# A change to a kernel

A Trainium2 kernel in Tile. Each change is traced through the code before it is run; then its result is given, and at the end why.

## The inputs

From the reference program:

~~~python
kernel_name = 'mk_macaron_d2_jaxref_r8_f7df9a'
~~~

The reference program's inputs, by name, type and shape:

~~~text
L0_attn_x: float32 [2, 1024, 256]
L0_attn_ln1_g: float32 [256]
L0_attn_ln1_b: float32 [256]
L0_attn_ln2_g: float32 [256]
L0_attn_ln2_b: float32 [256]
L0_attn_tm_decay: float32 [256]
L0_attn_tm_first: float32 [256]
L0_attn_tm_mk: float32 [1, 1, 256]
L0_attn_tm_mv: float32 [1, 1, 256]
L0_attn_tm_mr: float32 [1, 1, 256]
L0_attn_Wk: float32 [256, 256]
L0_attn_Wv: float32 [256, 256]
L0_attn_Wr: float32 [256, 256]
L0_attn_Wo: float32 [256, 256]
L0_attn_cm_mk: float32 [1, 1, 256]
L0_attn_cm_mr: float32 [1, 1, 256]
L0_attn_Wkey: float32 [1024, 256]
L0_attn_Wval: float32 [256, 1024]
L0_attn_Wcr: float32 [256, 256]
L0_ffn_gate_w: float32 [256, 8]
L0_ffn_w_gate: float32 [8, 256, 176]
L0_ffn_w_up: float32 [8, 256, 176]
L0_ffn_w_down: float32 [8, 176, 256]
L0_ffn_sw_gate: float32 [256, 352]
L0_ffn_sw_up: float32 [256, 352]
L0_ffn_sw_down: float32 [352, 256]
L1_attn_W_in: float32 [768, 256]
L1_attn_b_in: float32 [768]
L1_attn_W_out: float32 [256, 256]
L1_attn_b_out: float32 [256]
L1_ffn_gate_w: float32 [256, 32]
L1_ffn_wg: float32 [32, 256, 96]
L1_ffn_wu: float32 [32, 256, 96]
L1_ffn_wd: float32 [32, 96, 256]
L1_ffn_sg: float32 [256, 192]
L1_ffn_su: float32 [256, 192]
L1_ffn_sd: float32 [192, 256]
~~~

## The kernel

This version passes the check below. Parts that the changes do not touch are left out, as marked.

~~~python
from contextlib import ExitStack
import concourse.bass as bass
import concourse.tile as tile
from concourse import mybir
from concourse._compat import with_exitstack
from concourse.masks import make_identity, make_upper_triangular
F32 = mybir.dt.float32
I32 = mybir.dt.int32
AF = mybir.ActivationFunctionType
ALU = mybir.AluOpType
AX = mybir.AxisListType
P = 128
D = 256
DC = D // P
BATCH, SEQ = 2, 1024
NTOK = BATCH * SEQ
NT = NTOK // P
BT = 4
TB = BT * P
NB = NTOK // TB
TPB = SEQ // P
EPS = 1e-5
ROT = D // 2
FF = 4 * D
MOE = {
# ... lines 26 to 33 stand in the diff
    ctx.enter_context(tc.block(schedule_with_timeline_sim=True))
    const = ctx.enter_context(tc.tile_pool(name="const", bufs=1))
    xpool = ctx.enter_context(tc.tile_pool(name="x", bufs=1))
    work = ctx.enter_context(tc.tile_pool(name="work", bufs=2))
    small = ctx.enter_context(tc.tile_pool(name="small", bufs=2))
    back = ctx.enter_context(tc.tile_pool(name="back", bufs=2))
    psum = ctx.enter_context(
        tc.tile_pool(name="psum", bufs=2, space=bass.MemoryType.PSUM)
    )
    def bank(tag, name):
        return psum.tile([P, TB], F32, tag=tag, name=name)
    ident = const.tile([P, P], F32, name="ident")
    make_identity(nc, ident)
    eps = const.tile([P, 1], F32, name="eps")
    nc.gpsimd.memset(eps, EPS)
    ones = const.tile([P, 1], F32, name="ones")
    nc.gpsimd.memset(ones, 1.0)
    SYNC = mybir.DependencyInfo(mybir.DependencyClass.Sync, mybir.DependencyReason.DATA)
    numbers_i = const.tile([P, NT], I32, name="numbers_i")
# ... lines 53 to 68 stand in the diff
        x.append(xt)
    def load_x(b):
        for t in range(BT * b, BT * b + BT):
            nc.sync.dma_start(out=x[t], in_=a["x"][t * P : (t + 1) * P, :])
    def load_square(pool, name):
        rows, cols = a[name].shape
# ... lines 75 to 93 stand in the diff
            nc.tensor.transpose(
                pt[:, i * P : (i + 1) * P], src[i][:, c * P : (c + 1) * P], ident
            )
        return pt
    def quad(pool, tag, name, bufs=None):
        t = pool.tile([P, BT, D], F32, tag=tag, name=name, bufs=bufs)
        return [t[:, i, :] for i in range(BT)]
    def route(w, lg, name, taken=None, comb=None):
        E, K = w["E"], w["K"]
        S = E + 8 - K
# ... lines 104 to 106 left out
        if K == 2:
# ... lines 108 to 113 left out
            tot = small.tile([P, BT], F32, tag="tot", name=f"tot_{name}")
# ... lines 115 to 125 left out
        rest = small.tile([P, BT, S], F32, tag="rest", name=f"rest_{name}")
        for i in range(BT):
            nc.vector.match_replace(rest[:, i, :], m8[:, i, :], s[:, i, :], -2.0)
        if taken is None:
            taken = small.tile([P, BT, E], F32, tag="taken", name=f"taken_{name}")
        nc.vector.tensor_scalar(taken, rest[:, :, 0:E], -1.5, None, ALU.is_lt)
        if comb is None:
            comb = small.tile([P, BT, E], F32, tag="comb", name=f"comb_{name}")
        nc.vector.tensor_tensor(comb, sc, taken, ALU.mult)
        if K == 2:
            nc.vector.tensor_scalar(comb, comb, 0.5, None, ALU.mult)
# ... lines 137 to 145 stand in the diff
        return comb
    def sparse_tiles(pool, layer):
        m = MOE[layer]
        E, H = m["E"], m["H"]
        C = -(-H // P)
        HP = H // C
        SH = 2 * H
        SU = -(-4 * H // TB)
# ... lines 154 to 157 left out
        return dict(
            m,
            C=C,
            HP=HP,
# ... lines 162 to 168 stand in the diff
            router=pool.tile([P, DC, E], F32, name=f"{layer}router"),
        )
    def load_sparse(w, layer, down_pool, pieces, after_first=None):
        nc.sync.dma_start(
            out=w["router"], in_=a[f"{layer}_router"].rearrange("(c p) e -> p c e", p=P)
        )
        SH, SU, H, E = w["SH"], w["SU"], w["H"], w["E"]
        if down_pool is not None:
            w["down"] = down_pool.tile([w["HP"], E, w["C"], D], F32, name=f"{layer}down")
# ... lines 178 to 192 left out
        for lo in range(0, E, step):
# ... lines 194 to 212 left out
    def fill_slots(xs, n, behind=None):
        zero = const.tile([P, D], F32, tag="zero", name=f"zero_{n}")
        nc.gpsimd.memset(zero, 0.0)
        d = nc.sync.dma_start(
            out=xs.rearrange("(n p) d -> p n d", p=P),
            in_=zero.unsqueeze(1).to_broadcast([P, n, D]),
        )
# ... lines 220 to 344 stand in the diff
                        d.ins, group=f"slots_{name}", reason="a slot is one pair's"
                    )
# ... lines 347 to 372 stand in the diff
        def gates(dst, pg, width, sub):
            g = work.tile([P, width], F32, tag="g", name=f"g_{sub}", bufs=4)
            nc.scalar.activation(g, pg[:, 0:width], AF.Silu)
# ... lines 376 to 389 stand in the diff
                    )
                gates(h[:, u * W : (u + 1) * W], pg, W, f"{name}_{t}_{u}")
            return h
        def turn(h, pieces, sub):
            pt = bank("pt", f"ph_{sub}")
            n = len(pieces)
            hT = work.tile([P, n, P], F32, tag="hT", name=f"hT_{sub}", bufs=3)
            for k, (r, m) in enumerate(pieces):
                nc.tensor.transpose(pt[0:m, k * P : (k + 1) * P], h[:, r : r + m], ident)
            lo = 0
            while lo < n:
                hi = lo
                while hi < n and pieces[hi][1] == pieces[lo][1]:
                    hi += 1
                m = pieces[lo][1]
                nc.scalar.copy(
                    hT[0:m, lo:hi, :].rearrange("p k t -> p (k t)"), pt[0:m, lo * P : hi * P]
# ... lines 407 to 419 stand in the diff
                    hT = hTs.pop(t)
                    py = bank("py", f"py_{name}_{t}")[:, 0:D]
                    for k, (r, m) in enumerate(rows):
                        nc.tensor.matmul(
                            py,
                            hT[0:m, k, :],
                            w["sdown"][0:m, k, :],
# ... lines 427 to 437 stand in the diff
            xbs[b] = xb
        def features(b):
            xb = xbs.pop(b)
            px = bank("pb", f"px_{name}_{b}")
            for c in range(DC):
                nc.tensor.transpose(
                    px[:, c * P : (c + 1) * P], xb[:, c * P : (c + 1) * P], ident
                )
            xbT = moe.tile([P, DC, P], F32, tag="xbT", name=f"xbT_{name}_{b}", bufs=2)
# ... lines 447 to 454 left out
        def inner(b):
            if b == 0:
                look_up(0)
            xbT = xbTs.pop(b)
# ... lines 459 to 473 left out
        def outward(b):
            hT, e = bhT.pop(b), ws.pop(b)
            py = bank("py", f"py_{name}_b{b}")[:, 0:D]
            for k in range(C):
                nc.tensor.matmul(
                    py,
                    hT[0:HP, k, :],
                    w["down"][:, bass.ds(e, 1), k, :].rearrange("p e d -> p (e d)"),
                    start=(k == 0),
                    stop=(k == C - 1),
                )
            yb = moe.tile([P, D], F32, tag="yb", name=f"yb_{name}_{b}", bufs=3)
            nc.vector.tensor_copy(yb, py)
            d = nc.sync.dma_start(out=ys[b * P : (b + 1) * P, :], in_=yb)
            stored.append(d.ins)
# ... lines 489 to 495 stand in the diff
                in_=ys[0 : n * P, :],
                in_offset=bass.IndirectOffsetOnAxis(ap=idx[:, t, k : k + 1], axis=0),
            )
            for s in stored[0:n]:
                tc.add_manual_dep(d.ins, s.name, SYNC, reason="the blocks are done")
# ... lines 501 to 560 stand in the diff
        for v in ("ln1_g", "ln1_b", "ln2_g", "ln2_b", "tm_first", "tm_mk", "tm_mv", "tm_mr", "cm_mk", "cm_mr"):
            t = pool.tile([P, DC], F32, name=f"v_{v}")
            with nc.allow_non_contiguous_dma(reason="256 numbers, once"):
                nc.sync.dma_start(out=t, in_=a[v].rearrange("(c p) -> p c", p=P))
            rw[v] = t
            if "_m" in v:
                u = pool.tile([P, DC], F32, name=f"u_{v}")
                nc.vector.tensor_scalar(u, t, -1.0, 1.0, ALU.mult, ALU.add)
# ... lines 569 to 571 left out
    def shifted(src, g, bias, tag, b, before, name):
# ... lines 573 to 579 left out
        for c in range(DC):
            nc.scalar.activation(
# ... lines 582 to 584 left out
                bias=bias[:, c : c + 1],
                scale=g[:, c : c + 1],
# ... lines 587 to 617 left out
    held = {}
    def time_mix_job(b):
        name = f"tm_{b}"
        xb = x[BT * b : BT * b + BT]
        def prep():
            xl = quad(rw["pool"], "xl", f"xl_{name}", bufs=3)
# ... lines 624 to 627 left out
        def main():
# ... lines 629 to 633 left out
            for oc in range(DC):
                pk = bank("pa", f"pk_{name}_{oc}")
                pv = bank("pb", f"pv_{name}_{oc}")
                pr = bank("py", f"pr_{name}_{oc}")
# ... lines 638 to 654 left out
            for i in range(BT):
                po = bank("py", f"po_{name}_{i}")[:, 0:D]
# ... lines 657 to 660 left out
    def channel_mix_job(b):
        name = f"cm_{b}"
        xb = x[BT * b : BT * b + BT]
        def prep():
            before = held[("h2", b - 1)] if b * TB % SEQ else None
# ... lines 666 to 669 left out
                nc.gpsimd.tensor_tensor(xb[i], xb[i], held["xl", b][i], ALU.add)
        def main():
# ... lines 672 to 682 left out
            for i in range(BT):
                pr = bank("pb", f"pcr_{name}_{i}")[:, 0:D]
# ... lines 685 to 689 left out
                nc.vector.tensor_tensor(sr, sr, pv, ALU.mult)
                nc.gpsimd.tensor_tensor(xb[i], xb[i], sr, ALU.add)
                yield
        return prep, main
    at = {}
    def load_attention(pool):
        at["WinT"] = load_square(pool, "WinT")
        at["WoutT"] = load_square(pool, "WoutT")
# ... lines 698 to 722 stand in the diff
                for c in range(DC):
                    nc.tensor.matmul(
                        ps,
                        xT[:, c, t * P : (t + 1) * P],
                        at["WinT"][:, c, cols],
# ... lines 728 to 769 stand in the diff
                    pt[:, c * P : (c + 1) * P], qk[:, 0, c * P : (c + 1) * P], ident
                )
            nc.scalar.copy(
# ... lines 773 to 825 stand in the diff
    w0 = sparse_tiles(l0_pool, "L0")
    def rest_of_x():
        for b in range(1, NB):
            load_x(b)
        fill_slots(xs["L0"], moe_blocks(MOE["L0"]))
    load_sparse(w0, "L0", l0_pool, 4, after_first=rest_of_x)
    rwkv = [time_mix_job(0)]
    for b in range(1, NB):
        rwkv += [time_mix_job(b), channel_mix_job(b - 1)]
# ... lines 835 to 896 stand in the diff
    from concourse.bass_utils import run_bass_kernel_spmd
    i = {k: np.asarray(v) for k, v in inputs.items()}
    f32 = np.float32
    def experts(w):
        return w.transpose(1, 0, 2).reshape(w.shape[1], -1)
    arrays = {"x": i["L0_attn_x"].reshape(NTOK, D)}
    for layer, src, (g, u, d, sg, su, sd) in (
        ("L0", "L0_ffn_", ("w_gate", "w_up", "w_down", "sw_gate", "sw_up", "sw_down")),
# ... lines 905 to 937 left out
~~~

## The check

Each version is built for the chip and then run in the instruction-level simulator with its race detector on. The run must end, and the outputs must be finite and agree with the reference within bounds. A version can fail by a data race, a semaphore race, a deadlock, NaN or inf, wrong values, a read of memory that it has not written, or a refusal by the build. The simulator fills memory that was never written with NaN and refuses most reads of bytes that still belong to an earlier tile. Tile gives a tile its slot at its first write; tiles of one tag take their slots in the order in which the code first writes them, while other ready work may be reordered; a deadlock over slots is found when the kernel is built. The race detector takes semaphore waits and drains, with what follows from them, as order. Queue order serves between TensorE's matmuls and transposes, except in the row-tile case below; on another engine it does not order a compute instruction's write after an earlier compute instruction's read, whatever the distance. It also counts as data races, when nothing orders them, two engines on one PSUM bank and 32-partition quadrant, reads included; two matmuls from different row tiles of one tiling mode into one bank and quadrant; and two Pool instructions in which different Q7 cores both read or both write the same 16 partitions, the cores being counted from each operand's start partition. A wait on an engine's compute instruction covers its earlier compute instructions. Most reads of SBUF or PSUM bytes last written under another tensor's name are refused, padding included.

## Change 1, to the kernel above

~~~diff
--- before.py
+++ after.py
@@ -26,8 +26,8 @@
     "L0": dict(E=8, K=2, H=176),
     "L1": dict(E=32, K=6, H=96),
 }
-def moe_blocks(m):
-    return (NTOK * m["K"] + m["E"] * (P - 1)) // P
+def moe_blocks(m, tiles=NT):
+    return (tiles * P * m["K"] + m["E"] * (P - 1)) // P
 @with_exitstack
 def macaron_kernel(ctx: ExitStack, tc: tile.TileContext, a: dict, out: bass.AP):
     nc = tc.nc
@@ -53,16 +53,26 @@
     nc.gpsimd.iota(numbers_i, pattern=[[1, NT]], base=0, channel_multiplier=0)
     numbers = const.tile([P, NT], F32, name="numbers")
     nc.vector.tensor_copy(numbers, numbers_i)
-    row_i = const.tile([P, 1], I32, name="row_i")
-    nc.gpsimd.iota(row_i, pattern=[[0, 1]], base=0, channel_multiplier=1)
-    row = const.tile([P, 1], F32, name="row")
-    nc.vector.tensor_copy(row, row_i)
     steps128 = const.tile([P, NT], F32, name="steps128")
     nc.vector.tensor_scalar(steps128, numbers, float(P), None, ALU.mult)
     before = const.tile([P, P], F32, name="before")
     make_upper_triangular(nc, before, 1.0, diag=False)
     every = const.tile([P, P], F32, name="every")
     nc.gpsimd.memset(every, 1.0)
+    before128 = const.tile([P, 32], F32, name="before128")
+    nc.vector.tensor_scalar(before128, before[:, 0:32], float(P), None, ALU.mult)
+    upto128 = const.tile([P, 32], F32, name="upto128")
+    nc.vector.scalar_tensor_tensor(
+        upto128, ident[:, 0:32], float(P), before128, ALU.mult, ALU.add
+    )
+    behind128 = const.tile([P, 32], F32, name="behind128")
+    nc.vector.tensor_scalar(behind128, upto128, -1.0, float(P), ALU.mult, ALU.add)
+    row_of_i = const.tile([P, P], I32, name="row_of_i")
+    nc.gpsimd.iota(row_of_i, pattern=[[1, P]], base=0, channel_multiplier=0)
+    row_of = const.tile([P, P], F32, name="row_of")
+    nc.vector.tensor_copy(row_of, row_of_i)
+    row128 = const.tile([P, P], F32, name="row128")
+    nc.vector.tensor_scalar(row128, row_of, float(P), None, ALU.mult)
     x = []
     for t in range(NT):
         xt = xpool.tile([P, D], F32, name=f"x{t}")
@@ -75,19 +85,30 @@
         w = pool.tile([P, rows // P, cols], F32, name=f"w_{name}")
         nc.sync.dma_start(out=w, in_=a[name].rearrange("(c p) o -> p c o", p=P))
         return w
-    def normalize(src, dst, n, name):
-        mv = small.tile([P, n, 2], F32, tag="mv", name=f"mv_{name}")
+    def statistics(src, n, name):
+        mv = small.tile([P, n, 2], F32, tag="mv", name=f"mv_{name}", bufs=4)
         for i in range(n):
             st = small.tile([P, 6], F32, tag="st", name=f"st_{name}_{i}", bufs=4)
             nc.vector.bn_stats(st, src[i])
             nc.vector.bn_aggr(mv[:, i, :], st)
-        rstd = small.tile([P, n], F32, tag="rstd", name=f"rstd_{name}")
+        rstd = small.tile([P, n], F32, tag="rstd", name=f"rstd_{name}", bufs=4)
         nc.scalar.activation(rstd, mv[:, :, 1], AF.Sqrt, bias=eps)
         nc.vector.reciprocal(rstd, rstd)
+        shift = small.tile([P, n], F32, tag="shift", name=f"shift_{name}", bufs=4)
+        nc.vector.scalar_tensor_tensor(shift, mv[:, :, 0], -1.0, rstd, ALU.mult, ALU.mult)
+        return rstd, shift
+    def normalize(src, dst, n, name):
+        rstd, shift = statistics(src, n, name)
         for i in range(n):
-            nc.vector.tensor_scalar(
-                dst[i], src[i], mv[:, i, 0:1], rstd[:, i : i + 1], ALU.subtract, ALU.mult
-            )
+            if i % 2:
+                nc.scalar.activation(
+                    dst[i], src[i], AF.Identity, bias=shift[:, i : i + 1], scale=rstd[:, i : i + 1]
+                )
+            else:
+                nc.vector.tensor_scalar(
+                    dst[i], src[i], rstd[:, i : i + 1], shift[:, i : i + 1], ALU.mult, ALU.add
+                )
+        return rstd, shift
     def transposed(src, c, name):
         pt = bank("pt", f"pt_{name}_{c}")
         for i in range(BT):
@@ -137,9 +158,8 @@
         else:
             tot = small.tile([P, BT], F32, tag="tot", name=f"tot_{name}")
             nc.vector.tensor_reduce(tot, comb, AX.X, ALU.add)
-            nc.vector.tensor_scalar(tot, tot, 1e-20, None, ALU.add)
+            nc.vector.tensor_scalar(tot, tot, 1e-20, 2.0, ALU.add, ALU.mult)
             nc.vector.reciprocal(tot, tot)
-            nc.vector.tensor_scalar(tot, tot, 0.5, None, ALU.mult)
             nc.vector.tensor_tensor(
                 comb, comb, tot.unsqueeze(2).to_broadcast([P, BT, E]), ALU.mult
             )
@@ -162,7 +182,6 @@
             SH=SH,
             SU=SU,
             rows=rows,
-            blocks=moe_blocks(m),
             gu=pool.tile([P, DC, E, 2, H], F32, name=f"{layer}gu"),
             sgu=pool.tile([P, DC, SU, 2, SH // SU], F32, name=f"{layer}sgu"),
             sdown=pool.tile([P, SC, D], F32, name=f"{layer}sdown"),
@@ -220,125 +239,135 @@
         if behind is not None:
             tc.add_manual_dep(d.ins, behind.name, SYNC, reason="not beside the blocks' loads")
     HT = NT // 2
+    QK = 3
     WHO = 4
-    def sparse_moe(layer, w, nth, xs, ys, moe, last=False):
-        name = f"{layer}_{nth}"
-        E, K, H, C, HP, NBLK = (w[k] for k in ("E", "K", "H", "C", "HP", "blocks"))
+    XB = 5
+    def sparse_moe(layer, w, name, first_tile, tiles, xs, ys, moe, last=False):
+        E, K, H, C, HP = (w[k] for k in ("E", "K", "H", "C", "HP"))
         SH, SU, rows = w["SH"], w["SU"], w["rows"]
-        first = (HT * P * K + E * (P - 1)) // P
-        xs, ys = xs[0 : NBLK * P, :], ys[0 : NBLK * P, :]
-        taken = moe.tile([P, NT, E], F32, tag="taken", name=f"taken_{name}")
-        comb = moe.tile([P, NT, E], F32, tag="comb", name=f"comb_{name}")
-        past = moe.tile([P, NT + 1, E], F32, tag="past", name=f"past_{name}")
-        slot = moe.tile([P, NT, E], F32, tag="slot", name=f"slot_{name}")
-        top = back.tile([P, NT, 8], F32, tag="top", name=f"top_{name}", bufs=2)
-        idx = back.tile([P, NT, K], I32, tag="idx", name=f"idx_{name}", bufs=2)
-        wk = back.tile([P, NT, K], F32, tag="wk", name=f"wk_{name}", bufs=2)
+        NBLK = moe_blocks(w, tiles)
+        GT = tiles // 2
+        first = moe_blocks(w, GT)
+        xo = x[first_tile : first_tile + tiles]
+        taken = moe.tile([P, tiles, E], F32, tag="taken", name=f"taken_{name}", bufs=2)
+        comb = moe.tile([P, tiles, E], F32, tag="comb", name=f"comb_{name}", bufs=2)
+        slot = moe.tile([P, tiles, E], F32, tag="slot", name=f"slot_{name}", bufs=2)
+        top = back.tile([P, tiles, 8], F32, tag="top", name=f"top_{name}", bufs=2)
+        idx = back.tile([P, tiles, K], I32, tag="idx", name=f"idx_{name}", bufs=2)
+        wk = back.tile([P, tiles, K], F32, tag="wk", name=f"wk_{name}", bufs=2)
         who = moe.tile([P, P], I32, tag="who", name=f"who_{name}", bufs=2)
-        ends = moe.tile([P, 2, E], F32, tag="ends", name=f"ends_{name}")
-        xn = [moe.tile([P, HT, D], F32, tag="xn", name=f"xn_{name}_{h}", bufs=2) for h in range(2)]
-        xT = [
-            moe.tile([P, DC, HT * P], F32, tag="xT", name=f"xTs_{name}_{h}", bufs=2)
-            for h in range(2)
-        ]
-        scattered, stored, far = [], [], {}
+        xn, xT = {}, {}
+        scattered, stored, open_ = [], [], {}
+        def places(t):
+            h, i = divmod(t, HT)
+            if h not in xn:
+                xn[h] = moe.tile([P, HT, D], F32, tag="xn", name=f"xn_{name}_{h}", bufs=2)
+                xT[h] = moe.tile([P, DC, SEQ], F32, tag="xT", name=f"xTs_{name}_{h}", bufs=2)
+            return xn[h], xT[h], i
         def prep(b):
             sub = f"{name}_{b}"
-            h, o = divmod(BT * b, HT)
             ts = slice(BT * b, BT * b + BT)
-            xb = [xn[h][:, o + i, :] for i in range(BT)]
-            normalize(x[ts], xb, BT, sub)
+            xb, xbT, o = places(BT * b)
+            xb = [xb[:, o + i, :] for i in range(BT)]
+            normalize(xo[ts], xb, BT, sub)
             for c in range(DC):
-                nc.scalar.copy(xT[h][:, c, o * P : o * P + TB], transposed(xb, c, sub))
+                nc.scalar.copy(xbT[:, c, o * P : o * P + TB], transposed(xb, c, sub))
             lg = bank("pt", f"lg_{sub}")[:, 0 : BT * E].rearrange("p (t e) -> p t e", e=E)
             for i in range(BT):
                 for c in range(DC):
                     nc.tensor.matmul(
                         lg[:, i, :],
-                        xT[h][:, c, (o + i) * P : (o + i + 1) * P],
+                        xbT[:, c, (o + i) * P : (o + i + 1) * P],
                         w["router"][:, c, :],
                         start=(c == 0),
                         stop=(c == DC - 1),
                     )
             route(w, lg, sub, taken[:, ts, :], comb[:, ts, :])
-        def running(src, sub):
-            end, d = src, 1
-            while d < E:
-                nxt = small.tile([P, E], F32, tag="end", name=f"end_{sub}_{d}", bufs=3)
-                nc.vector.tensor_copy(nxt[:, 0:d], end[:, 0:d])
-                nc.vector.tensor_tensor(
-                    nxt[:, d:E], end[:, d:E], end[:, 0 : E - d], ALU.add
-                )
-                end, d = nxt, 2 * d
-            return end
-        def plan(h):
-            sub = f"{name}_{h}"
-            ts = slice(HT * h, HT * h + HT)
-            if h == 0:
-                nc.vector.memset(past[:, 0, :], 0.0)
-            for t in range(HT * h, HT * h + HT):
-                nc.vector.tensor_tensor(
-                    past[:, t + 1, :], past[:, t, :], taken[:, t, :], ALU.add
-                )
-            pr = bank("pt", f"rank_{sub}")[:, 0 : HT * E]
+        def plan(g):
+            sub = f"{name}_{g}"
+            lo, hi = GT * g, GT * g + GT
+            pc = bank("pt", f"count_{sub}")
+            for t in range(lo, hi):
+                nc.tensor.matmul(
+                    pc[0:E, 0:1], taken[:, t, :], ones, start=(t == lo), stop=(t == hi - 1)
+                )
+            count = small.tile([E, 1], F32, tag="count", name=f"count_{sub}", bufs=3)
+            if g == 0:
+                nc.vector.tensor_copy(count, pc[0:E, 0:1])
+            else:
+                nc.vector.tensor_tensor(count, pc[0:E, 0:1], open_["count"], ALU.add)
+            over = small.tile([E, hi], F32, tag="over", name=f"over_{sub}")
+            nc.vector.tensor_scalar(over, steps128[0:E, 0:hi], count, None, ALU.is_lt)
+            own = small.tile([E, 1], F32, tag="own", name=f"own_{sub}", bufs=3)
+            nc.vector.tensor_reduce(own, over, AX.X, ALU.add)
+            if g == 1:
+                nc.vector.tensor_tensor(own, own, open_["own"], ALU.subtract)
+            own0 = own if g == 0 else open_["own"]
+            pr = bank("py", f"rank_{sub}")[:, 0 : GT * E].rearrange("p (t e) -> p t e", e=E)
+            nc.tensor.matmul(pr, before, taken[:, lo:hi, :], start=True, stop=False)
+            for t in range(hi - 1):
+                d = max(lo, t + 1)
+                nc.tensor.matmul(
+                    pr[:, d - lo : GT, :],
+                    every,
+                    taken[:, t : t + 1, :].to_broadcast([P, hi - d, E]),
+                    start=False,
+                    stop=False,
+                )
             nc.tensor.matmul(
-                pr, before, taken[:, ts, :].rearrange("p t e -> p (t e)"), start=True, stop=False
-            )
-            nc.tensor.matmul(
-                pr, every, past[:, ts, :].rearrange("p t e -> p (t e)"), start=False, stop=True
-            )
-            pn = bank("pt", f"count_{sub}")[:, 0:E]
-            nc.tensor.matmul(pn, every, past[:, HT * h + HT, :], start=True, stop=True)
-            over = moe.tile([P, E, NT], F32, tag="over", name=f"over_{sub}")
-            nc.vector.tensor_tensor(
-                over,
-                pn.unsqueeze(2).to_broadcast([P, E, NT]),
-                steps128.unsqueeze(1).to_broadcast([P, E, NT]),
-                ALU.is_gt,
-            )
-            own = small.tile([P, E], F32, tag="own", name=f"own_{sub}", bufs=3)
-            nc.vector.tensor_reduce(own, over, AX.X, ALU.add)
-            if h == 1:
-                nc.vector.tensor_tensor(own, own, far["own"], ALU.subtract)
-            end = running(own, sub)
-            if h == 0:
-                nc.vector.tensor_copy(ends[:, 0, :], end)
+                pr,
+                own0.to_broadcast([E, P]),
+                before128[0:E, 0:E].unsqueeze(1).to_broadcast([E, GT, E]),
+                start=False,
+                stop=True,
+            )
+            sl, tk = slot[:, lo:hi, :], taken[:, lo:hi, :]
+            if g == 0:
+                nc.vector.scalar_tensor_tensor(sl, pr, 1.0, tk, ALU.add, ALU.mult)
             else:
-                nc.vector.tensor_tensor(
-                    ends[:, 1, :], end, ends[:, 0, E - 1 : E].to_broadcast([P, E]), ALU.add
-                )
-            base = small.tile([P, E], F32, tag="base", name=f"base_{sub}", bufs=3)
-            nc.vector.tensor_tensor(base, ends[:, h, :], own, ALU.subtract)
-            nc.vector.tensor_scalar(base, base, float(P), 1.0, ALU.mult, ALU.add)
-            rank = pr.rearrange("p (t e) -> p t e", e=E)
-            sl = slot[:, ts, :]
-            def wide(v):
-                return v.unsqueeze(1).to_broadcast([P, HT, E])
-            if h == 0:
-                nc.vector.tensor_tensor(sl, rank, wide(base), ALU.add)
-                limit = small.tile([P, E], F32, tag="limit", name=f"limit_{sub}")
-                nc.vector.tensor_scalar(limit, own, float(P), None, ALU.mult)
-                far.update(own=own, base=base, limit=limit)
+                pb = bank("pt", f"far_{sub}")
+                nc.tensor.matmul(
+                    pb[:, 0:E], own0.to_broadcast([E, P]), upto128[0:E, 0:E], start=True, stop=True
+                )
+                nc.tensor.matmul(
+                    pb[:, E : 2 * E],
+                    own0.to_broadcast([E, P]),
+                    behind128[0:E, 0:E],
+                    start=True,
+                    stop=False,
+                )
+                nc.tensor.matmul(
+                    pb[:, E : 2 * E],
+                    own.to_broadcast([E, P]),
+                    before128[0:E, 0:E],
+                    start=False,
+                    stop=True,
+                )
+                far = small.tile([P, 2 * E], F32, tag="far", name=f"far_{sub}")
+                nc.vector.tensor_copy(far, pb[:, 0 : 2 * E])
+                wide = [
+                    far[:, z * E : (z + 1) * E].unsqueeze(1).to_broadcast([P, GT, E])
+                    for z in range(2)
+                ]
+                nc.vector.tensor_tensor(sl, pr, wide[0], ALU.is_ge)
+                nc.vector.tensor_tensor(sl, sl, wide[1], ALU.mult)
+                nc.vector.scalar_tensor_tensor(sl, pr, 1.0, sl, ALU.add, ALU.add)
+                nc.vector.tensor_tensor(sl, sl, tk, ALU.mult)
+            for t in range(lo, hi):
+                nc.vector.max(top[:, t, :], slot[:, t, :])
+            nc.vector.tensor_scalar(idx[:, lo:hi, :], top[:, lo:hi, 0:K], -1.0, None, ALU.add)
+            if g == 0:
+                open_.update(count=count, own=own)
             else:
-                nc.vector.tensor_tensor(base, base, far["base"], ALU.subtract)
-                nc.vector.tensor_tensor(base, base, far["limit"], ALU.subtract)
-                beyond = moe.tile([P, HT, E], F32, tag="yb", name=f"beyond_{sub}", bufs=3)
-                nc.vector.tensor_tensor(beyond, rank, wide(far["limit"]), ALU.is_ge)
-                nc.vector.tensor_tensor(beyond, beyond, wide(base), ALU.mult)
-                nc.vector.tensor_tensor(sl, rank, wide(far["base"]), ALU.add)
-                nc.vector.tensor_tensor(sl, sl, beyond, ALU.add)
-            nc.vector.tensor_tensor(sl, sl, taken[:, ts, :], ALU.mult)
-            for t in range(HT * h, HT * h + HT):
-                nc.vector.max(top[:, t, :], slot[:, t, :])
-            nc.vector.tensor_scalar(idx[:, ts, :], top[:, ts, 0:K], -1.0, None, ALU.add)
-        def scatter(h):
-            for i in range(HT):
-                t = HT * h + i
+                open_["more"] = own
+        def scatter(g):
+            for t in range(GT * g, GT * g + GT):
+                xb, _, i = places(t)
                 for k in range(K):
                     d = nc.gpsimd.indirect_dma_start(
                         out=xs,
                         out_offset=bass.IndirectOffsetOnAxis(ap=idx[:, t, k : k + 1], axis=0),
-                        in_=xn[h][:, i, :],
+                        in_=xb[:, i, :],
                         in_offset=None,
                     )
                     tc.declare_no_dep(
@@ -347,26 +376,48 @@
                     tc.add_to_no_dep_group(f"slots_{name}", d.ins)
                     scattered.append(d.ins)
         def owners():
-            passed = small.tile([P, 2 * E], F32, tag="passed", name=f"passed_{name}")
-            nc.vector.tensor_scalar(
-                passed, ends.rearrange("p h e -> p (h e)"), row, None, ALU.is_le
-            )
-            owner = small.tile([P, 1], F32, tag="owner", name=f"owner_{name}")
-            nc.vector.tensor_reduce(owner, passed, AX.X, ALU.add)
-            second = small.tile([P, 1], F32, tag="second", name=f"second_{name}")
-            nc.vector.tensor_scalar(second, owner, float(E), float(E), ALU.is_ge, ALU.mult)
-            nc.vector.tensor_tensor(owner, owner, second, ALU.subtract)
-            spread = moe.tile([P, P], F32, tag="xb", name=f"spread_{name}", bufs=4)
-            nc.vector.tensor_scalar(spread, ident, owner, None, ALU.mult)
+            pc = bank("pt", f"ends_{name}")
+            nc.tensor.matmul(
+                pc[0:E, 0:1], upto128[0:E, 0:E], open_["own"], start=True, stop=True
+            )
+            nc.tensor.matmul(
+                pc[0:E, 1:2],
+                every[0:E, 0:1].to_broadcast([E, E]),
+                open_["own"],
+                start=True,
+                stop=True,
+            )
+            nc.tensor.matmul(
+                pc[0:E, 2:3], upto128[0:E, 0:E], open_["more"], start=True, stop=True
+            )
+            ends = small.tile([E, 3], F32, tag="ends", name=f"ends_{name}")
+            nc.vector.tensor_copy(ends, pc[0:E, 0:3])
+            nc.vector.scalar_tensor_tensor(
+                ends[:, 1:2], ends[:, 1:2], float(P), ends[:, 2:3], ALU.mult, ALU.add
+            )
+            passed = small.tile([E, 2, P], F32, tag="passed", name=f"passed_{name}")
+            for z in range(2):
+                nc.vector.tensor_scalar(
+                    passed[:, z, :], row128[0:E, :], ends[:, z : z + 1], None, ALU.is_ge
+                )
             po = bank("pt", f"owners_{name}")[:, 0:P]
-            nc.tensor.matmul(po, every, spread, start=True, stop=True)
-            nc.vector.tensor_scalar(who, po, float(E - 1), None, ALU.min)
-        def weights(h):
-            ts = slice(HT * h, HT * h + HT)
-            same = moe.tile([P, HT, E], F32, tag="yb", name=f"same_{name}_{h}", bufs=3)
+            for z in range(2):
+                nc.tensor.matmul(po, every[0:E, :], passed[:, z, :], start=(z == 0), stop=(z == 1))
+            second = small.tile([P, P], F32, tag="second", name=f"second_{name}", bufs=1)
+            nc.vector.tensor_scalar(second, po, float(E), float(E), ALU.is_ge, ALU.mult)
+            nc.vector.tensor_tensor(second, po, second, ALU.subtract)
+            nc.vector.tensor_scalar(who, second, float(E - 1), None, ALU.min)
+        def weights(g):
+            ts = slice(GT * g, GT * g + GT)
             for k in range(K):
+                same = moe.tile(
+                    [P, GT, E], F32, tag="same", name=f"same_{name}_{g}_{k}", bufs=1
+                )
                 nc.vector.tensor_tensor(
-                    same, slot[:, ts, :], top[:, ts, k : k + 1].to_broadcast([P, HT, E]), ALU.is_equal
+                    same,
+                    slot[:, ts, :],
+                    top[:, ts, k : k + 1].to_broadcast([P, GT, E]),
+                    ALU.is_equal,
                 )
                 nc.vector.tensor_tensor(same, same, comb[:, ts, :], ALU.mult)
                 nc.vector.tensor_reduce(wk[:, ts, k], same, AX.X, ALU.add)
@@ -376,14 +427,14 @@
             nc.vector.tensor_tensor(dst, g, pg[:, width : 2 * width], ALU.mult)
         def shared_hidden(t):
             h = work.tile([P, SH], F32, tag="h", name=f"h_{name}_{t}")
-            half, i = divmod(t, HT)
+            _, xbT, i = places(t)
             W = SH // SU
             for u in range(SU):
                 pg = bank("pa" if u % 2 == 0 else "pb", f"pg_{name}_{t}_{u}")[:, 0 : 2 * W]
                 for c in range(DC):
                     nc.tensor.matmul(
                         pg,
-                        xT[half][:, c, i * P : (i + 1) * P],
+                        xbT[:, c, i * P : (i + 1) * P],
                         w["sgu"][:, c, u, :, :].rearrange("p z w -> p (z w)"),
                         start=(c == 0),
                         stop=(c == DC - 1),
@@ -407,13 +458,12 @@
                 )
                 lo = hi
             return hT
-        def shared(h):
+        def shared(t0, t1):
             hs, hTs = {}, {}
-            t0 = HT * h
-            for q in range(t0, t0 + HT + 2):
-                if q < t0 + HT:
+            for q in range(t0, t1 + 2):
+                if q < t1:
                     hs[q] = shared_hidden(q)
-                if t0 <= q - 1 < t0 + HT:
+                if t0 <= q - 1 < t1:
                     hTs[q - 1] = turn(hs.pop(q - 1), rows, f"{name}_{q - 1}")
                 if q >= t0 + 2:
                     t = q - 2
@@ -427,11 +477,11 @@
                             start=(k == 0),
                             stop=(k == len(rows) - 1),
                         )
-                    nc.vector.scalar_tensor_tensor(x[t], py, 0.5, x[t], ALU.mult, ALU.add)
+                    nc.vector.scalar_tensor_tensor(xo[t], py, 0.5, xo[t], ALU.mult, ALU.add)
         pieces = [(k * HP, HP) for k in range(C)]
         xbs, xbTs, ws, bh, bhT = {}, {}, {}, {}, {}
         def fetch(b):
-            xb = moe.tile([P, D], F32, tag="xb", name=f"xb_{name}_{b}", bufs=4)
+            xb = moe.tile([P, D], F32, tag="xb", name=f"xb_{name}_{b}", bufs=XB)
             d = nc.sync.dma_start(out=xb, in_=xs[b * P : (b + 1) * P, :])
             for s in scattered:
                 tc.add_manual_dep(d.ins, s.name, SYNC, reason="all tokens are at their slots")
@@ -489,7 +539,7 @@
         gathered, latest = {}, {}
         def gather(t, k):
             yk = back.tile([P, D], F32, tag="yk", name=f"yk_{name}_{t}_{k}", bufs=8)
-            n = first if t < HT else NBLK
+            n = first if t < GT else NBLK
             d = nc.gpsimd.indirect_dma_start(
                 out=yk,
                 out_offset=None,
@@ -501,60 +551,47 @@
             gathered[t, k] = yk
         def add_back(t, k):
             added = nc.vector.scalar_tensor_tensor(
-                x[t], gathered.pop((t, k)), wk[:, t, k : k + 1], x[t], ALU.mult, ALU.add
+                xo[t], gathered.pop((t, k)), wk[:, t, k : k + 1], xo[t], ALU.mult, ALU.add
             )
             latest["add"] = added.ins
             if last and k == K - 1:
-                nc.sync.dma_start(out=out[t * P : (t + 1) * P, :], in_=x[t])
-        def combine(h, lag=4):
-            pairs = [(t, k) for t in range(HT * h, HT * h + HT) for k in range(K)]
+                g = first_tile + t
+                nc.sync.dma_start(out=out[g * P : (g + 1) * P, :], in_=xo[t])
+        def combine(t0, t1, lag=4):
+            pairs = [(t, k) for t in range(t0, t1) for k in range(K)]
             for n in range(len(pairs) + lag):
                 if n < len(pairs):
                     gather(*pairs[n])
                 if n >= lag:
                     add_back(*pairs[n - lag])
                 yield
-        def blocks(rate):
-            side = combine(0)
-            for q in range(NBLK + 4):
-                if q < NBLK:
+        def blocks(b0=0, b1=NBLK):
+            for q in range(b0, b1 + 4):
+                if q < b1:
                     fetch(q)
-                if 0 <= q - 1 < NBLK:
+                if b0 <= q - 1 < b1:
                     features(q - 1)
-                if 0 <= q - 2 < NBLK:
+                if b0 <= q - 2 < b1:
                     inner(q - 2)
-                if 0 <= q - 3 < NBLK:
+                if b0 <= q - 3 < b1:
                     bhT[q - 3] = turn(bh.pop(q - 3), pieces, f"{name}_b{q - 3}")
-                if q >= 4:
+                if q >= b0 + 4:
                     outward(q - 4)
-                if q - 4 >= first:
-                    for _ in range(rate):
-                        next(side, None)
                 yield
-            for _ in side:
-                yield
-        def ready(h):
-            for b in range(HT // BT * h, HT // BT * (h + 1)):
+        def ready(g):
+            for b in range(GT // BT * g, GT // BT * (g + 1)):
                 prep(b)
-                yield
-            plan(h)
-            yield
-        def dispatch(h):
-            for _ in ready(h):
-                pass
-            scatter(h)
-            if h == 1:
-                owners()
+            plan(g)
+            scatter(g)
         return dict(
             ready=ready,
-            scatter=scatter,
             owners=owners,
-            dispatch=dispatch,
             weights=weights,
             shared=shared,
             blocks=blocks,
             combine=combine,
             latest=latest,
+            first=first,
         )
     rw = {}
     def load_rwkv(pool):
@@ -698,25 +735,38 @@
         for k, n in (("b_in", 3 * D), ("b_out", D)):
             at[k] = pool.tile([P, n], F32, name=f"bc_{k}")
             nc.sync.dma_start(out=at[k], in_=a[k].partition_broadcast(P))
-        for k in ("cos", "sin"):
-            at[k] = pool.tile([P, TPB, ROT], F32, name=f"at_{k}")
-            nc.sync.dma_start(out=at[k], in_=a[k].rearrange("(t p) f -> p t f", p=P))
+        at["turns"] = pool.tile([P, 2, TPB, ROT // 2], F32, name="at_turns")
+    def load_turns(moe):
+        for t in range(TPB):
+            both = moe.tile([P, 2, ROT], F32, tag="turn", name=f"turn_table_{t}", bufs=2)
+            for k, table in enumerate(("cos", "sin")):
+                nc.sync.dma_start(out=both[:, k, :], in_=a[table][t * P : (t + 1) * P, :])
+            nc.vector.tensor_copy(
+                at["turns"][:, :, t, :],
+                both.rearrange("p k (n two) -> p k n two", two=2)[:, :, :, 1],
+            )
     def attend(s, moe):
         name = f"at_{s}"
         xs = x[TPB * s : TPB * s + TPB]
         xl = moe.tile([P, TPB, D], F32, tag="xn", name=f"axl_{name}", bufs=2)
         xT = moe.tile([P, DC, SEQ], F32, tag="xT", name=f"axT_{name}", bufs=2)
-        for g in range(TPB // BT):
-            xg = xs[g * BT : g * BT + BT]
-            lg = [xl[:, g * BT + i, :] for i in range(BT)]
-            normalize(xg, lg, BT, f"{name}_{g}")
+        ss = small.tile([P, TPB], F32, tag="ss", name=f"ss_{name}")
+        minus = {}
+        def norms(g):
+            ts = slice(g * BT, (g + 1) * BT)
+            lg = [xl[:, t, :] for t in range(TPB)][ts]
+            rstd, minus[g] = normalize(xs[ts], lg, BT, f"{name}_{g}")
             for c in range(DC):
                 nc.scalar.copy(
                     xT[:, c, g * TB : (g + 1) * TB], transposed(lg, c, f"{name}_{g}")
                 )
-            yield
-        acc = moe.tile([P, D], F32, tag="kvacc", name=f"kvacc_{name}")
-        for t in range(TPB):
+            more = small.tile([P, BT], F32, tag="more", name=f"more_{name}_{g}")
+            nc.vector.tensor_scalar(more, rstd, 1.0, None, ALU.add)
+            for i, xt in enumerate(xs[ts]):
+                nc.vector.scalar_tensor_tensor(
+                    xt, xt, more[:, i : i + 1], at["b_out"], ALU.mult, ALU.add
+                )
+        def tile_of(t):
             pqk = bank("pa", f"pqk_{name}_{t}")
             pv = bank("pb", f"pav_{name}_{t}")[:, 0:D]
             for ps, cols in ((pqk, slice(0, 2 * D)), (pv, slice(2 * D, 3 * D))):
@@ -728,42 +778,35 @@
                         start=(c == 0),
                         stop=(c == DC - 1),
                     )
-            qk = moe.tile([P, 2, D], F32, tag="qk", name=f"qk_{name}_{t}", bufs=2)
+            qk = moe.tile([P, 2, D], F32, tag="qk", name=f"qk_{name}_{t}", bufs=QK)
             nc.vector.tensor_tensor(
                 qk.rearrange("p q d -> p (q d)"), pqk, at["b_in"][:, 0 : 2 * D], ALU.add
             )
-            v = moe.tile([P, D], F32, tag="yb", name=f"v_{name}_{t}", bufs=3)
+            v = xl[:, t, :]
             nc.vector.tensor_tensor(v, pv, at["b_in"][:, 2 * D : 3 * D], ALU.add)
-            turn = moe.tile([P, 2, ROT], F32, tag="xb", name=f"turn_{name}_{t}", bufs=4)
+            turn = moe.tile([P, 2, ROT], F32, tag="turn", name=f"turn_{name}_{t}", bufs=2)
             pairs = qk.rearrange("p q (n two) -> p q n two", two=2)[:, :, 0 : ROT // 2, :]
             turned = turn.rearrange("p q (n two) -> p q n two", two=2)
-            sines = at["sin"][:, t, :].rearrange("p (n two) -> p n two", two=2)
-            for z in range(2):
-                nc.vector.tensor_tensor(
-                    turned[:, :, :, z],
-                    pairs[:, :, :, 1 - z],
-                    sines[:, :, z].unsqueeze(1).to_broadcast([P, 2, ROT // 2]),
-                    ALU.mult,
-                )
+            sines = at["turns"][:, 1, t, :].unsqueeze(1).to_broadcast([P, 2, ROT // 2])
+            nc.vector.scalar_tensor_tensor(
+                turned[:, :, :, 0], pairs[:, :, :, 1], -1.0, sines, ALU.mult, ALU.mult
+            )
+            nc.vector.tensor_tensor(turned[:, :, :, 1], pairs[:, :, :, 0], sines, ALU.mult)
+            nc.vector.tensor_tensor(
+                pairs,
+                pairs,
+                at["turns"][:, 0, t, :].unsqueeze(1).unsqueeze(3).to_broadcast([P, 2, ROT // 2, 2]),
+                ALU.mult,
+            )
             rot = qk[:, :, 0:ROT]
-            nc.vector.tensor_tensor(
-                rot,
-                rot,
-                at["cos"][:, t, :].unsqueeze(1).to_broadcast([P, 2, ROT]),
-                ALU.mult,
-            )
             nc.vector.tensor_tensor(rot, rot, turn, ALU.add)
-            sq = moe.tile([P, D], F32, tag="xb", name=f"sq_{name}_{t}", bufs=4)
-            ss = small.tile([P, 1], F32, tag="ss", name=f"ss_{name}_{t}")
-            nc.scalar.activation(sq, qk[:, 1, :], AF.Square, accum_out=ss)
-            nc.vector.tensor_scalar(ss, ss, 1e-24, None, ALU.max)
-            nc.scalar.activation(ss, ss, AF.Sqrt)
-            nc.vector.reciprocal(ss, ss)
-            if t == 0:
-                nc.vector.scalar_tensor_tensor(acc, qk[:, 1, :], ss, v, ALU.mult, ALU.mult)
-            else:
-                nc.vector.scalar_tensor_tensor(v, qk[:, 1, :], ss, v, ALU.mult, ALU.mult)
-                nc.vector.tensor_tensor(acc, acc, v, ALU.add)
+            nc.vector.tensor_tensor(v, v, qk[:, 1, :], ALU.mult)
+            nc.scalar.activation(
+                turn.rearrange("p q d -> p (q d)"),
+                qk[:, 1, :],
+                AF.Square,
+                accum_out=ss[:, t : t + 1],
+            )
             pt = bank("py", f"pqT_{name}_{t}")
             for c in range(DC):
                 nc.tensor.transpose(
@@ -773,53 +816,57 @@
                 xT[:, :, t * P : (t + 1) * P],
                 pt[:, 0 : DC * P].rearrange("p (c t) -> p c t", c=DC),
             )
-            nc.vector.tensor_tensor(xs[t], xs[t], xl[:, t, :], ALU.add)
-            nc.vector.tensor_tensor(xs[t], xs[t], at["b_out"], ALU.add)
-            yield
-        wA = moe.tile([P, DC, D], F32, tag="qk", name=f"wA_{name}", bufs=2)
+        for g in range(TPB // BT):
+            norms(g)
+            for t in range(g * BT, (g + 1) * BT):
+                tile_of(t)
+        nc.vector.tensor_scalar(ss, ss, 1e-24, None, ALU.max)
+        nc.scalar.activation(ss, ss, AF.Sqrt)
+        nc.vector.reciprocal(ss, ss)
+        wA = moe.tile([P, DC, D], F32, tag="qk", name=f"wA_{name}", bufs=QK)
         pA = bank("pt", f"pA_{name}")
         A = small.tile([P, DC], F32, tag="A", name=f"A_{name}")
         for c in range(DC):
-            nc.tensor.matmul(
-                pA[:, c : c + 1], acc[:, c * P : (c + 1) * P], ones, start=True, stop=True
-            )
+            for t in range(TPB):
+                nc.tensor.matmul(
+                    pA[:, c : c + 1],
+                    xl[:, t, c * P : (c + 1) * P],
+                    ss[:, t : t + 1],
+                    start=(t == 0),
+                    stop=(t == TPB - 1),
+                )
         nc.vector.tensor_copy(A, pA[:, 0:DC])
         for c in range(DC):
             nc.vector.tensor_scalar(
                 wA[:, c, :], at["WoutT"][:, c, :], A[:, c : c + 1], None, ALU.mult
             )
-        for t in range(TPB):
+        def out_of(t):
             po = bank("py", f"po_{name}_{t}")[:, 0:D]
             down(po, xT, t, wA)
-            nc.vector.tensor_tensor(xs[t], po, xs[t], ALU.add)
-            yield
-    def run(jobs, first_prepared, then=None, at=1):
-        if not first_prepared:
-            jobs[0][0]()
+            g, i = divmod(t, BT)
+            nc.vector.scalar_tensor_tensor(
+                xs[t], po, minus[g][:, i : i + 1], xs[t], ALU.add, ALU.add
+            )
+        return out_of
+    def run(jobs):
+        jobs[0][0]()
         for j, (_, main) in enumerate(jobs):
-            nxt = jobs[j + 1][0] if j + 1 < len(jobs) else then
+            nxt = jobs[j + 1][0] if j + 1 < len(jobs) else None
             for n, _ in enumerate(main()):
-                if nxt is not None and n == at:
+                if nxt is not None and n == 1:
                     nxt()
                     nxt = None
             if nxt is not None:
                 nxt()
-    def beside(main, side, rate=1.0, after=0):
-        due = 0.0
-        for n, _ in enumerate(main):
-            if n >= after:
-                due += rate
-                while due >= 1:
-                    next(side, None)
-                    due -= 1
-    def finish(*parts):
+    def all_of(*parts):
         for p in parts:
             for _ in p:
                 pass
     xs, ys = {}, {}
-    for k, m in MOE.items():
-        xs[k] = tc.dram_tile([moe_blocks(m) * P, D], F32, name=f"xs_{k}")
-        ys[k] = tc.dram_tile([moe_blocks(m) * P, D], F32, name=f"ys_{k}")
+    for k, layer, tiles in (("L0", "L0", NT), ("A", "L1", HT), ("B", "L1", HT)):
+        n = moe_blocks(MOE[layer], tiles)
+        xs[k] = tc.dram_tile([n * P, D], F32, name=f"xs_{k}")
+        ys[k] = tc.dram_tile([n * P, D], F32, name=f"ys_{k}")
     load_x(0)
     l0_stack = ExitStack()
     l0_pool = l0_stack.enter_context(tc.tile_pool(name="l0", bufs=1, side="right"))
@@ -835,62 +882,85 @@
     rwkv.append(channel_mix_job(NB - 1))
     with tc.tile_pool(name="rwkvw", bufs=1) as weights:
         with tc.tile_pool(name="moe_L0_0", bufs=1) as pool:
-            m = sparse_moe("L0", w0, 0, xs["L0"], ys["L0"], pool)
-            m["dispatch"](0)
-            m["dispatch"](1)
+            m = sparse_moe("L0", w0, "L0_0", 0, NT, xs["L0"], ys["L0"], pool)
+            m["ready"](0)
+            m["ready"](1)
+            m["owners"]()
             load_rwkv(weights)
-            m["shared"](0)
             m["weights"](0)
-            m["shared"](1)
             m["weights"](1)
-            finish(m["blocks"](2))
-        finish(m["combine"](1))
-        fill_slots(xs["L1"], moe_blocks(MOE["L1"]), behind=m["latest"]["add"])
+            m["shared"](0, HT)
+            m["shared"](HT, NT)
+            blocks = m["blocks"]()
+            for n, _ in enumerate(blocks):
+                if n == m["first"] + 4:
+                    break
+            all_of(m["combine"](0, HT), blocks)
+        all_of(m["combine"](HT, NT))
+        for k in ("A", "B"):
+            fill_slots(xs[k], moe_blocks(MOE["L1"], HT), behind=m["latest"]["add"])
         with tc.tile_pool(name="rwkv", bufs=1) as pool:
             rw["pool"] = pool
-            run(rwkv, False)
+            run(rwkv)
     moe_pool = ctx.enter_context(tc.tile_pool(name="moe", bufs=1))
     l1_pool = ctx.enter_context(tc.tile_pool(name="l1", bufs=1))
     w1 = sparse_tiles(l1_pool, "L1")
     load_sparse(w1, "L1", None, 4)
-    m0 = sparse_moe("L0", w0, 1, xs["L0"], ys["L0"], moe_pool)
-    m0["dispatch"](0)
-    m0["dispatch"](1)
-    m0["shared"](0)
+    m0 = sparse_moe("L0", w0, "L0_1", 0, NT, xs["L0"], ys["L0"], moe_pool)
+    def of_half(n, h):
+        k = "AB"[h]
+        return sparse_moe(
+            "L1", w1, f"L1_{n}{k}", HT * h, HT, xs[k], ys[k], moe_pool, last=n == 1
+        )
+    def begin(m, out_of=None):
+        for g in range(2):
+            for t in range(BT * g, BT * g + BT):
+                if out_of is not None:
+                    out_of(t)
+            m["ready"](g)
+        m["owners"]()
+        m["weights"](0)
+        m["weights"](1)
+    m0["ready"](0)
+    m0["ready"](1)
+    m0["owners"]()
     m0["weights"](0)
-    m0["shared"](1)
     m0["weights"](1)
-    m1 = sparse_moe("L1", w1, 0, xs["L1"], ys["L1"], moe_pool)
-    ready = m1["ready"](0)
-    beside(m0["blocks"](2), ready, rate=0.5, after=36)
+    m0["shared"](0, HT)
+    m0["shared"](HT, NT)
+    blocks = m0["blocks"]()
+    for n, _ in enumerate(blocks):
+        if n == m0["first"] + 4:
+            break
+    all_of(m0["combine"](0, HT))
+    m1 = [of_half(0, 0)]
+    begin(m1[0])
+    all_of(blocks)
     l0_stack.close()
     at_pool = ctx.enter_context(tc.tile_pool(name="attention", bufs=1, side="right"))
     w1["down"] = at_pool.tile([w1["HP"], w1["E"], w1["C"], D], F32, name="L1down")
     for lo in range(0, w1["E"], 8):
         load_down(w1, "L1", lo, 8)
     load_attention(at_pool)
-    finish(m0["combine"](1), ready)
-    m1["scatter"](0)
-    m1["dispatch"](1)
-    m1["shared"](0)
-    m1["weights"](0)
-    m1["shared"](1)
-    m1["weights"](1)
-    finish(m1["blocks"](1))
-    m2 = sparse_moe("L1", w1, 1, xs["L1"], ys["L1"], moe_pool, last=True)
-    rest = m1["combine"](1)
-    beside(attend(0, moe_pool), rest, rate=1.6)
-    beside(m2["ready"](0), rest, rate=5)
-    finish(rest)
-    m2["scatter"](0)
-    m2["shared"](0)
-    finish(attend(1, moe_pool))
-    m2["dispatch"](1)
-    m2["weights"](0)
-    m2["shared"](1)
-    m2["weights"](1)
-    finish(m2["blocks"](1))
-    finish(m2["combine"](1))
+    load_turns(moe_pool)
+    all_of(m0["combine"](HT, NT))
+    m1.append(of_half(0, 1))
+    begin(m1[1])
+    m1[0]["shared"](0, HT)
+    all_of(m1[0]["blocks"]())
+    m2 = []
+    for h in range(2):
+        all_of(m1[h]["combine"](0, HT))
+        out_of = attend(h, moe_pool)
+        m2.append(of_half(1, h))
+        begin(m2[h], out_of)
+        other = m1[1] if h == 0 else m2[0]
+        other["shared"](0, HT)
+        all_of(other["blocks"]())
+    all_of(m2[0]["combine"](0, HT))
+    m2[1]["shared"](0, HT)
+    all_of(m2[1]["blocks"]())
+    all_of(m2[1]["combine"](0, HT))
 def kernel(**inputs):
     import numpy as np
     import concourse.bacc as bacc
~~~

### Trace

1. The hunks in diff order.
- `moe_blocks` takes `tiles`. Constants `before128`, `upto128`, `behind128`, `row128` arrive and `row` goes.
- `normalize` splits into `statistics` plus mixed ScalarE/VectorE writes. Tags `mv`, `rstd`, `shift` get bufs=4.
- `route` folds the 0.5 into `tot`.
- `sparse_moe` works on `tiles` tiles from `first_tile`. `taken`, `comb`, `slot` get bufs=2. `xn`, `xT` are made lazily by `places`, bufs=2.
- `plan` counts on E partitions (`count`, `over`, `own`) and ranks in a `py` bank. `owners` uses matmuls. `weights` uses tag `same`.
- `shared`, `combine`, `blocks` take ranges. `xb` has 5 buffers.
- `attend` returns `out_of`, keeping `xT`, `wA` and `minus` alive. Rotary tables move to `at["turns"]`.
- The driver splits L1 into halves A and B, with `begin` placing `out_of` between the `ready` calls.

2. Constants. `before[k,m]` is 1 for k<m, so `upto128` is 128 for k<=m, and `behind128 = -upto128 + 128` is 128 for k>m. Each is written before `plan` reads it, under its own name. They are sound on the first 32 rows.

3. Are the ranks right? For L1, GT=4 and E=32, so `pr` is 128 fp32 columns, inside one bank. Group 0 has t=0,1,2 with d=1,2,3. Group 1 has lo=4, hi=8: t=0..3 gives d=4 (all four tiles) and t=6 gives d=7. Only the first matmul has `start=True`, so the rest add. The last one adds 128 times the blocks of lower experts. In group 1 `pr >= far[0]` means rank >= 128*own0[e]. Adding `far[1]` gives rank + 128*(total0 - own0[e]) + 128*(own1 of lower experts), the wanted second-region slot.

4. In `far`, the second group's `start=True` hits the same bank as `pb[:, 0:E]`. The Trainium skill's PSUM page states that the flag clears bits and not data, and the first group is already complete, so its columns survive. The three columns of `ends` stand for the same reason.

5. Does `owners` name the right expert? `passed[e,z,b]` is 128*b >= ends. A block in region one gives a sum below E; a block in region two gives E plus a count, from which `second` takes E away. `tensor_scalar(who, second, E-1, min)` bounds the unused blocks.

6. `shift` lifetimes. `attend` keeps two tiles in `minus`. The following `prep(0)` and `prep(1)` take the third and fourth, and bufs=4 covers them.

7. `taken`, `idx`, `wk`, two slots each. The L1 order is m1[0], m1[1], m2[0], m2[1]. m2[0] is written after `m1[0]["combine"]` and m2[1] after `m1[1]["combine"]`, so at most two are live.

8. Tag `xT` in `moe_pool`, bufs=2. First writes in code order: `xTs_L0_1_0`, `xTs_L0_1_1`, `xTs_L1_0A_0`, `xTs_L1_0B_0`, `axT_at_0`, `xTs_L1_1A_0`. Call the slots s0 and s1.
- Both m0 tiles are last read by `m0["shared"]`, ahead of `begin(m1[0])`. 0A takes s0 and 0B takes s1.
- `m1[0]["shared"](0, HT)` comes before the loop over h, so 0A is free when `attend(0, moe_pool)` runs. `axT_at_0` takes s0.
- `begin(m2[0], out_of)` then runs `out_of(0..3)` followed by `m["ready"](0)`. Its `prep(0)` writes `nc.scalar.copy(xbT[:, c, ...], transposed(...))`, the first write of `xTs_L1_1A_0`.

9. Which slot can that write have?
- s0 is still owned by `axT_at_0`: `down(po, xT, t, wA)` for t=4..7 stands after `ready(0)`, in the second trip of `for g in range(2)`.
- s1 is still owned by `xTs_L1_0B_0`: `other["shared"](0, HT)`, with `other = m1[1]` at h=0, stands after `begin`, and `shared_hidden` reads `xbT[:, c, i*P:...]` for all eight tiles.
Three live tiles meet two slots. Only work later in code order can free one.

10. Can reordering bring that later work forward?
- `out_of(4)` needs `po` in tag `py`. Between `out_of(3)` and `out_of(4)` stands `bank("py", f"rank_{sub}")` of `plan(0)`, which must be first written earlier. Its matmuls read `taken`, written by `route` from `lg`, whose matmuls read the unwritten `xbT`. So `po_4` waits for the blocked copy.
- `m1[1]["shared"]` needs `turn` in tag `pt`. Ahead of it in `pt` stand `pt_..._0`, `pt_..._1` and `lg_...`. The two transposes may fill both banks, but their copies to `xbT` are blocked, so `lg` gets no bank and later `pt` tiles cannot be written. Without `turn`, tag `h` (bufs=2) stops after two tiles, so tiles 2..7 of `xTs_L1_0B_0` stay unread and s1 is never released.
Both exits close on the copy itself. The cycle does not depend on timing.

11. Does tag `xn` do the same? `xl` of `attend(0)` is last read by the `pA` matmuls before `out_of(0)`, and m1[1]'s `xn` by its scatter. A slot is free there, so the cycle belongs to `xT` alone.

12. The remaining places.
- Tag `qk`, QK=3: `wA` is held across `begin` and nothing else there asks for the tag.
- `yk` in `combine`: a lag of 4 against 8 buffers holds.
- Space: `past`, the wide `over`, `kvacc` and half of the rotary tables go, among others, against one more `xb`, one more `qk` and two `turn` tiles, among others. Growth is about nil and the total cannot be formed from the printed lines.
- `ss` is filled column by column through `accum_out` before it is read.

13. Weighing. The plan arithmetic, the PSUM flags and the small tags close. The `xT` slots do not: `xTs_L1_1A_0` waits for `axT_at_0` or `xTs_L1_0B_0`, and both wait through `py` or `pt` for it. It holds on every schedule and is met while the kernel is being built, before any value is computed. The forecast is a deadlock over slots.

Verdict before the run: it deadlocks (chance of passing: 4 in 100).

### Result

The version deadlocked.

~~~text
DeadlockException: Deadlock detected!
Tile s_L1_1B_0_11854 (needed by I-11855, InstMemset from kernel.py::126) is waiting for a slot of tag 's' of pool 'small' (bufs=2); all of that tag's slots are held by s_L1_1A_0_8943, s_L1_1A_1_9118.
Tile h_L1_0B_2_9332 (needed by I-9338, InstTensorTensor from kernel.py::427) is waiting for a slot of tag 'h' of pool 'work' (bufs=2); all of that tag's slots are held by h_L1_0B_0_9313, h_L1_0B_1_9320.
Tile pg_L1_0B_4_0_9365 (needed by I-9366, InstMatmult from kernel.py::435) is waiting for a slot of tag 'pa' of pool 'psum' (bufs=2); all of that tag's slots are held by pg_L1_0B_2_0_9333, pg_L1_0B_3_0_9349.
Tile px_L1_0B_4_9508 (needed by I-9509, InstMatmult from kernel.py::493) is waiting for a slot of tag 'pb' of pool 'psum' (bufs=2); all of that tag's slots are held by px_L1_0B_2_9467, px_L1_0B_3_9485.
Tile xbT_L1_0B_2_9470 (needed by I-9471, InstTensorCopy from kernel.py::497) is waiting for a slot of tag 'xbT' of pool 'moe' (bufs=2); all of that tag's slots are held by xbT_L1_0B_0_9448, xbT_L1_0B_1_9455.
Tile xb_L1_0B_9_9599 (needed by I-9600, InstDMACopy from kernel.py::485) is waiting for a slot of tag 'xb' of pool 'moe' (bufs=5); all of that tag's slots are held by xb_L1_0B_4_9483, xb_L1_0B_5_9506, xb_L1_0B_6_9530, xb_L1_0B_7_9553, xb_L1_0B_8_9576.
Tile xTs_L1_1A_0_8899 (needed by I-8927, InstTensorCopy from kernel.py::274) is waiting for a slot of tag 'xT' of pool 'moe' (bufs=2); all of that tag's slots are held by axT_at_0_8608, xTs_L1_0B_0_6004.
If the tiles on a line above must be live at the same time, raise bufs= for their tag or give some of them another tag.
  line 1004, in kernel: with tile.TileContext(nc) as tc:
~~~

## Trying a fix

Steps 8 to 10 found this: `xTs_L1_1A_0_8899` waits for tag `xT` (bufs=2), held by `axT_at_0_8608` and `xTs_L1_0B_0_6004`. A repair must end one life first. Moving `other["shared"](0, HT)` ahead of `begin` does so for both h and takes no SBUF, unlike a third buffer.

~~~diff
--- before.py
+++ after.py
@@ -954,7 +954,7 @@
         out_of = attend(h, moe_pool)
         m2.append(of_half(1, h))
-        begin(m2[h], out_of)
         other = m1[1] if h == 0 else m2[0]
         other["shared"](0, HT)
+        begin(m2[h], out_of)
         all_of(other["blocks"]())
     all_of(m2[0]["combine"](0, HT))
~~~

At h=0 the shared pass frees the slot of `xTs_L1_0B_0` before `xTs_L1_1A_0` is written; at h=1 it frees that of `xTs_L1_1A_0` for `xTs_L1_1B_0`. The pass changes only the other half's `x`, before that half is normalized or combined. The `qk` and `shift` tiles held across it are not asked for there. The other waits in the message follow from the blocked copy. What remains is a value fault or a race hidden so far. Chance of passing: 80 in 100.

The patched version passed the check.

The run confirms the swap: the kernel builds, and races and values pass; it was not run on a chip. The patch cures the fault for the check. It gives up the shared pass behind `begin`. "A repair must end one life first" is too strong: `bufs=3` on `xT` is another way, its space untested. "Before that half is normalized" is false: at h=0 `begin(m1[1])` had already normalized half B, and the pass precedes its next normalization, in `attend(1, moe_pool)`; at h=1 `begin(m2[0], out_of)` had already normalized half A, which is not normalized again.

## Why change 1 failed

The deciding rule, that tiles of one tag are first written in code order and a cycle over slots is found at build, comes from the check's description. Before the change, `attend(0, moe_pool)` ended before `m2["ready"](0)` began, both shared passes of `m1` stood ahead of it, and `m2["shared"](0)` stood ahead of `attend(1, moe_pool)`, so two slots were enough.

On a chip. The build stops while the instructions are being ordered, so no program exists and nothing reaches a chip.

The trace in hindsight. The forecast was right, and steps 8 to 10 decided it. Step 10 has a false statement: "so tiles 2..7 of `xTs_L1_0B_0` stay unread". The `pg` matmuls come before `gates` needs tag `h`, and with SU = 1 for L1 they all use tag `pa`, which has two banks. The message shows the `pg` tiles of 2 and 3 holding them and that of 4 waiting, so tiles 4..7 stay unread; the slot is held all the same. The result settles the doubt whether reordering could rescue the schedule. The patched version's pass bears out the rank and slot arithmetic of steps 3 to 5. It also settles the space question of step 12: the tiles fit, though the estimate of the growth itself stays unmeasured.

To carry over. When a change moves the first writes or the last readers of a tag's tiles, list the tiles in first-write order and, at each first write, find the readers of every earlier one. Where the tiles still to be read fill all the slots, at least one of them must have all its remaining accesses reachable without the blocked write: neither through its data, nor through a tag whose slots the blocked work's tiles hold or must take first, nor through any other order that ties them to it.
